# Semaphore bookkeeping for the rope-table load of a macaron MoE–attention–MoE kernel, and each engine's waits before the attention phase

A Trainium2 kernel in raw Bass, reviewed for correctness before it was run.

## The reference

~~~python
import numpy as np
import jax
import jax.numpy as jnp
def _softmax(x, axis=-1):
    return jax.nn.softmax(x, axis=axis)
def _gelu(x):
    return jax.nn.gelu(x, approximate=True)
def _silu(x):
    return jax.nn.silu(x)
def _sigmoid(x):
    return jax.nn.sigmoid(x)
def _layernorm(x, axis=-1, eps=1e-05):
    m = jnp.mean(x, axis=axis, keepdims=True)
    v = jnp.var(x, axis=axis, keepdims=True)
    return (x - m) / jnp.sqrt(v + eps)
def _scatter_add(tgt, idx, src, axis=0):
    return tgt.at[idx].add(src)
def _segment_sum(src, seg, n):
    return jax.ops.segment_sum(src, seg, n)
kernel_name = 'mk_macaron_d1_jaxref_r8_c119d0'
def setup_inputs(seed: int=0):
    np.random.seed(seed)
    _w = jnp.asarray
    def _L0_attn_setup():
        import jax, jax.numpy as jnp
        import numpy as np
        import math
        B, S, HID = (2, 256, 256)
        NH = 16
        QK_NOPE, QK_ROPE, KV_RANK, Q_RANK, V_DIM = (64, 64, 64, 64, 64)
        Q_HEAD = QK_NOPE + QK_ROPE
        ROPE_BASE = 10000.0
        FACTOR = 40.0
        BETA_FAST, BETA_SLOW = (32.0, 1.0)
        ORIG_MAX = 512
        MSCALE = 0.707
        SOFTMAX_SCALE = Q_HEAD ** (-0.5)
        def yarn_get_mscale(scale, mscale=1.0):
            if scale <= 1:
                return 1.0
            return 0.1 * mscale * math.log(scale) + 1.0
        def yarn_cos_sin(seq_len, dim):
            exponents = np.arange(0, dim, 2, dtype=np.float64) / dim
            freq_extra = 1.0 / ROPE_BASE ** exponents
            freq_inter = 1.0 / (FACTOR * ROPE_BASE ** exponents)
            def corr_dim(num_rot):
                return dim * math.log(ORIG_MAX / (num_rot * 2 * math.pi)) / (2 * math.log(ROPE_BASE))
            low = max(math.floor(corr_dim(BETA_FAST)), 0)
            high = min(math.ceil(corr_dim(BETA_SLOW)), dim - 1)
            if low == high:
                high = high + 0.001
            ramp = np.clip((np.arange(dim // 2, dtype=np.float64) - low) / (high - low), 0.0, 1.0)
            inv_freq_mask = 1.0 - ramp
            inv_freq = freq_inter * (1.0 - inv_freq_mask) + freq_extra * inv_freq_mask
            t = np.arange(seq_len, dtype=np.float64)
            freqs = np.outer(t, inv_freq)
            msc = yarn_get_mscale(FACTOR, MSCALE) / yarn_get_mscale(FACTOR, 0.0)
            emb = np.concatenate([freqs, freqs], axis=-1)
            return (jnp.asarray(np.cos(emb) * msc, jnp.float32), jnp.asarray(np.sin(emb) * msc, jnp.float32))
        def rms_norm(x, w, eps=1e-06):
            xf = x.astype(jnp.float32)
            var = jnp.mean(xf * xf, axis=-1, keepdims=True)
            return (xf * jax.lax.rsqrt(var + eps)).astype(x.dtype) * w
        def rotate_half(x):
            x1, x2 = jnp.split(x, 2, axis=-1)
            return jnp.concatenate([-x2, x1], axis=-1)
        def apply_rope(x, cos, sin):
            b, h, s, d = x.shape
            x = x.reshape(b, h, s, d // 2, 2).transpose(0, 1, 2, 4, 3).reshape(b, h, s, d)
            return x * cos + rotate_half(x) * sin
        key = jax.random.key(seed)
        ks = jax.random.split(key, 8)
        sc = 0.02
        return {'hidden_states': jax.random.normal(ks[0], (B, S, HID), jnp.float32), 'wq_a': jax.random.normal(ks[1], (HID, Q_RANK), jnp.float32) * sc, 'q_a_norm_w': jnp.ones((Q_RANK,), jnp.float32), 'wq_b': jax.random.normal(ks[2], (Q_RANK, NH * Q_HEAD), jnp.float32) * sc, 'wkv_a': jax.random.normal(ks[3], (HID, KV_RANK + QK_ROPE), jnp.float32) * sc, 'kv_a_norm_w': jnp.ones((KV_RANK,), jnp.float32), 'wkv_b': jax.random.normal(ks[4], (KV_RANK, NH * (QK_NOPE + V_DIM)), jnp.float32) * sc, 'wo': jax.random.normal(ks[5], (NH * V_DIM, HID), jnp.float32) * sc}
    _L0_attn_in = _L0_attn_setup()
    def _L0_ffn_setup():
        import jax, jax.numpy as jnp
        import numpy as np
        NUM_EXPERTS = 8
        TOP_K = 2
        EMB = 256
        MLP = 512
        B, S = (4, 128)
        key = jax.random.key(seed)
        ks = jax.random.split(key, 5)
        scale_x = 1.0
        return {'x': jax.random.normal(ks[0], (B, S, EMB), dtype=jnp.float32), 'gate_kernel': jax.random.normal(ks[1], (EMB, NUM_EXPERTS), dtype=jnp.float32) / np.sqrt(EMB), 'w0_kernel': jax.random.normal(ks[2], (NUM_EXPERTS, EMB, MLP), dtype=jnp.float32) / np.sqrt(EMB), 'w1_kernel': jax.random.normal(ks[3], (NUM_EXPERTS, EMB, MLP), dtype=jnp.float32) / np.sqrt(EMB), 'wo_kernel': jax.random.normal(ks[4], (NUM_EXPERTS, MLP, EMB), dtype=jnp.float32) / np.sqrt(MLP)}
    _L0_ffn_in = _L0_ffn_setup()
    _d = {'L0_attn_hidden_states': _L0_attn_in['hidden_states'], 'L0_attn_wq_a': _L0_attn_in['wq_a'], 'L0_attn_q_a_norm_w': _L0_attn_in['q_a_norm_w'], 'L0_attn_wq_b': _L0_attn_in['wq_b'], 'L0_attn_wkv_a': _L0_attn_in['wkv_a'], 'L0_attn_kv_a_norm_w': _L0_attn_in['kv_a_norm_w'], 'L0_attn_wkv_b': _L0_attn_in['wkv_b'], 'L0_attn_wo': _L0_attn_in['wo'], 'L0_ffn_gate_kernel': _L0_ffn_in['gate_kernel'], 'L0_ffn_w0_kernel': _L0_ffn_in['w0_kernel'], 'L0_ffn_w1_kernel': _L0_ffn_in['w1_kernel'], 'L0_ffn_wo_kernel': _L0_ffn_in['wo_kernel']}
    _x0 = _d['L0_attn_hidden_states']
    _d['L0_attn_hidden_states'] = jax.random.normal(jax.random.fold_in(jax.random.key(seed), 1), (4, 512, 256), dtype=_x0.dtype)
    del _x0
    return _d
def reference(L0_attn_hidden_states, L0_attn_wq_a, L0_attn_q_a_norm_w, L0_attn_wq_b, L0_attn_wkv_a, L0_attn_kv_a_norm_w, L0_attn_wkv_b, L0_attn_wo, L0_ffn_gate_kernel, L0_ffn_w0_kernel, L0_ffn_w1_kernel, L0_ffn_wo_kernel):
    def _L0_attn_ref(hidden_states, wq_a, q_a_norm_w, wq_b, wkv_a, kv_a_norm_w, wkv_b, wo):
        import jax, jax.numpy as jnp
        import numpy as np
        import math
        B, S, HID = (2, 256, 256)
        NH = 16
        QK_NOPE, QK_ROPE, KV_RANK, Q_RANK, V_DIM = (64, 64, 64, 64, 64)
        Q_HEAD = QK_NOPE + QK_ROPE
        ROPE_BASE = 10000.0
        FACTOR = 40.0
        BETA_FAST, BETA_SLOW = (32.0, 1.0)
        ORIG_MAX = 512
        MSCALE = 0.707
        SOFTMAX_SCALE = Q_HEAD ** (-0.5)
        def yarn_get_mscale(scale, mscale=1.0):
            if scale <= 1:
                return 1.0
            return 0.1 * mscale * math.log(scale) + 1.0
        def yarn_cos_sin(seq_len, dim):
            exponents = np.arange(0, dim, 2, dtype=np.float64) / dim
            freq_extra = 1.0 / ROPE_BASE ** exponents
            freq_inter = 1.0 / (FACTOR * ROPE_BASE ** exponents)
            def corr_dim(num_rot):
                return dim * math.log(ORIG_MAX / (num_rot * 2 * math.pi)) / (2 * math.log(ROPE_BASE))
            low = max(math.floor(corr_dim(BETA_FAST)), 0)
            high = min(math.ceil(corr_dim(BETA_SLOW)), dim - 1)
            if low == high:
                high = high + 0.001
            ramp = np.clip((np.arange(dim // 2, dtype=np.float64) - low) / (high - low), 0.0, 1.0)
            inv_freq_mask = 1.0 - ramp
            inv_freq = freq_inter * (1.0 - inv_freq_mask) + freq_extra * inv_freq_mask
            t = np.arange(seq_len, dtype=np.float64)
            freqs = np.outer(t, inv_freq)
            msc = yarn_get_mscale(FACTOR, MSCALE) / yarn_get_mscale(FACTOR, 0.0)
            emb = np.concatenate([freqs, freqs], axis=-1)
            return (jnp.asarray(np.cos(emb) * msc, jnp.float32), jnp.asarray(np.sin(emb) * msc, jnp.float32))
        def rms_norm(x, w, eps=1e-06):
            xf = x.astype(jnp.float32)
            var = jnp.mean(xf * xf, axis=-1, keepdims=True)
            return (xf * jax.lax.rsqrt(var + eps)).astype(x.dtype) * w
        def rotate_half(x):
            x1, x2 = jnp.split(x, 2, axis=-1)
            return jnp.concatenate([-x2, x1], axis=-1)
        def apply_rope(x, cos, sin):
            b, h, s, d = x.shape
            x = x.reshape(b, h, s, d // 2, 2).transpose(0, 1, 2, 4, 3).reshape(b, h, s, d)
            return x * cos + rotate_half(x) * sin
        b, s, _ = hidden_states.shape
        q = rms_norm(hidden_states @ wq_a, q_a_norm_w) @ wq_b
        q = q.reshape(b, s, NH, Q_HEAD).transpose(0, 2, 1, 3)
        q_nope, q_pe = (q[..., :QK_NOPE], q[..., QK_NOPE:])
        ckv = hidden_states @ wkv_a
        compressed_kv, k_pe = (ckv[..., :KV_RANK], ckv[..., KV_RANK:])
        k_pe = k_pe.reshape(b, s, 1, QK_ROPE).transpose(0, 2, 1, 3)
        kv = rms_norm(compressed_kv, kv_a_norm_w) @ wkv_b
        kv = kv.reshape(b, s, NH, QK_NOPE + V_DIM).transpose(0, 2, 1, 3)
        k_nope, value_states = (kv[..., :QK_NOPE], kv[..., QK_NOPE:])
        cos, sin = yarn_cos_sin(s, QK_ROPE)
        cos, sin = (cos[None, None], sin[None, None])
        k_pe = jnp.broadcast_to(k_pe, (b, NH, s, QK_ROPE))
        q_pe = apply_rope(q_pe, cos, sin)
        k_pe = apply_rope(k_pe, cos, sin)
        query_states = jnp.concatenate([q_nope, q_pe], axis=-1)
        key_states = jnp.concatenate([k_nope, k_pe], axis=-1)
        attn = jnp.einsum('bhqd,bhkd->bhqk', query_states, key_states) * SOFTMAX_SCALE
        attn = jax.nn.softmax(attn.astype(jnp.float32), axis=-1).astype(query_states.dtype)
        out = jnp.einsum('bhqk,bhkd->bhqd', attn, value_states)
        out = out.transpose(0, 2, 1, 3).reshape(b, s, NH * V_DIM)
        return out @ wo
    def _L0_ffn_ref(x, gate_kernel, w0_kernel, w1_kernel, wo_kernel):
        import jax, jax.numpy as jnp
        import numpy as np
        NUM_EXPERTS = 8
        TOP_K = 2
        EMB = 256
        MLP = 512
        B, S = (4, 128)
        gate_logits = jnp.einsum('bsd,de->bse', x, gate_kernel)
        top_k_weights, top_k_indices = jax.lax.top_k(gate_logits, TOP_K)
        top_k_weights = jax.nn.softmax(top_k_weights.astype(jnp.float32), axis=-1).astype(x.dtype)
        one_hot = jax.nn.one_hot(top_k_indices, NUM_EXPERTS, dtype=x.dtype)
        combine = jnp.einsum('bsk,bske->bse', top_k_weights, one_hot)
        h0 = jnp.einsum('bsd,edm->bsem', x, w0_kernel)
        h1 = jnp.einsum('bsd,edm->bsem', x, w1_kernel)
        inter = jax.nn.silu(h0) * h1
        out = jnp.einsum('bse,bsem,emd->bsd', combine, inter, wo_kernel)
        return out
    x = L0_attn_hidden_states
    x = x + 0.5 * _L0_ffn_ref(_layernorm(x, axis=-1), L0_ffn_gate_kernel, L0_ffn_w0_kernel, L0_ffn_w1_kernel, L0_ffn_wo_kernel)
    x = x + _L0_attn_ref(_layernorm(x, axis=-1), L0_attn_wq_a, L0_attn_q_a_norm_w, L0_attn_wq_b, L0_attn_wkv_a, L0_attn_kv_a_norm_w, L0_attn_wkv_b, L0_attn_wo)
    x = x + 0.5 * _L0_ffn_ref(_layernorm(x, axis=-1), L0_ffn_gate_kernel, L0_ffn_w0_kernel, L0_ffn_w1_kernel, L0_ffn_wo_kernel)
    return x
_drawn_inputs = setup_inputs
def setup_inputs(seed=0):
    import zlib
    import numpy as np
    out = dict(_drawn_inputs(seed))
    spreads = {'L0_attn_q_a_norm_w': (1.0, 0.6), 'L0_attn_kv_a_norm_w': (1.0, 0.6)}
    factors = {'L0_attn_wq_a': 8.0,
     'L0_attn_wq_b': 8.0,
     'L0_attn_wkv_a': 4.701,
     'L0_attn_wkv_b': 5.221,
     'L0_attn_wo': 5.548}
    for name, (base, spread) in spreads.items():
        noise = np.random.default_rng([zlib.crc32(name.encode()), seed]).standard_normal(out[name].shape)
        drawn = base * np.exp(spread * noise) if base else spread * noise
        out[name] = jnp.asarray(drawn.astype(out[name].dtype))
    for name, factor in factors.items():
        out[name] = (out[name] * factor).astype(out[name].dtype)
    return out
~~~

## The kernel before

This version failed with a semaphore race:

~~~text
SemaphoreRace: SP (I-69) increments semaphore 100:const_in from 48 to 64 and is not ordered after Pool (I-1701)'s wait for it >= 48, which can be met by SP (I-54) (incremented it to 16), SP (I-56) (incremented it to 32), SP (I-57) (incremented it to 48) and also by SP (I-56) (incremented it to 32), SP (I-57) (incremented it to 48) and this update: on hardware the wait may pass after either.
~~~

Parts that the change does not touch are left out, as marked.

~~~python
import math
from contextlib import ExitStack
import numpy as np
import concourse.bass as bass
from concourse import mybir
F32 = mybir.dt.float32
F32R = mybir.dt.float32r
I32 = mybir.dt.int32
U32 = mybir.dt.uint32
ALU = mybir.AluOpType
ACT = mybir.ActivationFunctionType
AX = mybir.AxisListType
P = 128
B, S, D = 4, 512, 256
T = B * S
NT = T // P
GT = S // P
NG = NT // GT
KC = D // P
GROUPS = (((0, 2), (2, 2), (4, GT), (8, GT), (12, GT)), tuple((2 * g, 2) for g in range(NT // 2)))
GN = 2
E, TOPK, MLP = 8, 2, 512
MC = MLP // P
REGION = T + P
TILES = (T * TOPK + E * (P - 1)) // P
SPARE = TILES - T * TOPK // P
ROW = D + 2
SKIP = 1 << 20
WEXP = 2 * KC * MLP + MC * D
WPIECE = WEXP // 3
NH, HD, ROPE = 16, 64, 64
HALF = ROPE // 2
PAIRS = NH // 2
SCALE = (HD + ROPE) ** -0.5
NPAIR = B * PAIRS
LN_EPS, RMS_EPS = 1e-5, 1e-6
F32_SHARED = 13 * S + P
PT_WORDS = 10 * GT * P
F32R_SHARED = 8 * S + PT_WORDS + B * GT * HD + 4 * 3 * P
BY_ACT, BY_DVE = (2, 3, 6), (0, 1, 4, 5, 7)
AHEAD = 3
VALUE_BANKS = (7, 0, 1, 7)
# ... lines 43 to 55 left out
C_ID, C_UP, C_ONE = 0, P, 2 * P
C_IOTA = 3 * P
C_BASE = C_IOTA + E
C_J = C_BASE + E
C_STEP = C_J + TILES
C_HALF = C_STEP + NT
C_LAND = C_HALF + NT
C_KCOS = C_LAND + TILES
C_KSIN = C_KCOS + GT * HALF
C_COS = C_KSIN + GT * HALF
C_SIN = C_COS + S
C_ALL = C_SIN + S
def constants():
    c = np.zeros((P, C_ALL), np.float32)
    c[:, C_ID:C_ID + P] = np.eye(P)
    c[:, C_UP:C_UP + P] = np.triu(np.ones((P, P)), 1)
# ... lines 72 to 78 left out
    cos, sin = rope_tables()
    c[:, C_KCOS:C_KSIN] = cos.reshape(GT, P, HALF).transpose(1, 0, 2).reshape(P, -1)
    c[:, C_KSIN:C_COS] = sin.reshape(GT, P, HALF).transpose(1, 0, 2).reshape(P, -1)
    c[:, C_COS:C_SIN] = np.tile(cos.T, (4, 1))
    c[:, C_SIN:C_ALL] = np.tile(sin.T, (4, 1))
# ... lines 84 to 93 left out
def build(nc, x_in, wq_a, qn_w, wq_rope, wq_in, wkv_a, kvn_w, wk_in, wv_in, wo, gate, w0, w1, wout, const, ids_in, out):
    xs = nc.dram_tensor("rows_by_expert", [E * REGION + SPARE * P, ROW], F32, kind="Internal").ap()
    xd = nc.dram_tensor("x_after_moe", [T, D], F32, kind="Internal").ap()
    invd = nc.dram_tensor("inverse_sums", [NPAIR, 2 * S], F32, kind="Internal").ap()
    atd = nc.dram_tensor("attended_transposed", [B * PAIRS * P, S], F32, kind="Internal").ap()
    ctx = ExitStack()
    with ctx:
        def sb(name, shape, dt=F32):
            return ctx.enter_context(nc.sbuf_tensor(name, shape, dt))
        def sem(name):
            return ctx.enter_context(nc.semaphore(name))
        def sems(name, n):
            return [sem(f"{name}{k}") for k in range(n)]
        bank = [ctx.enter_context(nc.psum_tensor(f"bank{k}", [P, 512], F32)) for k in range(8)]
# ... lines 108 to 112 left out
        parts = sb("split_rows_and_inner", [P, 2 * (3 * D + MLP)], F32R)
        cst = sb("constants", [P, C_ALL])
        ids = sb("token_ids", [P, NT], I32)
        gate_sb = sb("gate_weights", [P, KC, E])
# ... lines 117 to 145 left out
        def split_area(t, at, shape):
            n = int(np.prod(shape))
            names = "abcd"[:len(shape)]
            return t[:, at:at + n].rearrange(f"p ({' '.join(names)}) -> p {' '.join(names)}", **dict(zip(names, shape)))
        ident = cst[:, C_ID:C_ID + P]
        iota_e = cst[:, C_IOTA:C_IOTA + E]
        region_at = cst[:, C_BASE:C_BASE + E]
        minus_half = cst[:, C_HALF:C_HALF + NT]
        kcos = cst[:, C_KCOS:C_KSIN].rearrange("p (t c) -> p t c", t=GT)
        ksin = cst[:, C_KSIN:C_COS].rearrange("p (t c) -> p t c", t=GT)
        qcos, qsin = cst[:, C_COS:C_SIN], cst[:, C_SIN:C_ALL]
        stats = tiny([GT, 6])
        mv = tiny([NT, 2])
# ... lines 159 to 248 left out
        xTr = [wvo[:, 0:KC * S // D, :].rearrange("p a n -> p (a n)").rearrange("p (c n) -> p c n", c=KC),
               area(F32_SHARED + PAIRS * S, [KC, S])]
        const_in, x_in_sem = sem("const_in"), sems("x_group_in", NG)
        attw_in, xd_copied = sem("attw_in"), sem("xd_copied")
        zrow_ready = sem("zrow_ready")
        own_v, own_a, own_p = sem("own_v"), sem("own_a"), sem("own_p")
# ... lines 255 to 290 left out
        att_ready, att_stored = sem("att_ready"), sems("att_stored", 2)
        attl_in = sems("attl_in", 2)
        wo_psum, x2_ready, out_stored = sem("wo_psum"), sem("x2_ready"), sems("out_stored", 2)
        block = ctx.enter_context(nc.Block())
        def expert_steps(eng, step):
            step(0, 0)
            for k in (1, 2, 3):
                step(0, k)
            with eng.Fori(1, TILES // 3 - 1) as i:
                for k in (1, 2, 3):
                    step(i, k)
            for k in (1, 2):
                step(TILES // 3 - 1, k)
        def among(p, *these):
            return isinstance(p, int) and p in these
        def group_rows(f, g):
            t, n = GROUPS[f][g]
            return rows0[:, t:t + n, :, :] if f == 0 else rows[g % 3][:, 0:n, :, :]
        def group_slots(f, g):
            return slot[f][g if f == 0 else g % 3]
        def tile(k):
            return k % 2, k // 2
        def query_bank(p, part):
            return bank[(7, 6, 3)[part]] if among(p, 0) else bank[7]
        def pT_place(par, k):
            return k + 2 * par if k < 2 else k + 2
        def wait_pT(eng, p, k):
            if k in BY_ACT:
                eng.wait_ge(pT_by_act, p * len(BY_ACT) + BY_ACT.index(k) + 1)
            else:
                eng.wait_ge(pT_by_dve, p * len(BY_DVE) + BY_DVE.index(k) + 1)
        def is_first(i, k):
            return isinstance(i, int) and (i, k) == (0, 0)
        def is_last(i, k):
            return isinstance(i, int) and 3 * i + k == TILES - 1
        @block.sync
        def _(sp):
            first = x_in[0].rearrange("(t p) d -> p t d", p=P)
            sp.dma_start(cst[:, 0:C_KCOS], const[:, 0:C_KCOS]).then_inc(const_in, 16)
            sp.dma_start(xall[:, 0:GN, :], first[:, 0:GN, :]).then_inc(x_in_sem[0], 16)
            sp.dma_start(ids[:, :], ids_in).then_inc(const_in, 16)
            sp.dma_start(gate_sb[:, :, :], gate.rearrange("(c p) e -> p c e", p=P)).then_inc(const_in, 16)
            sp.dma_start(xall[:, GN:GT, :], first[:, GN:GT, :]).then_inc(x_rest_in, 16)
            for g in range(1, NG):
                sp.dma_start(xall[:, g * GT:(g + 1) * GT, :],
                             x_in[g].rearrange("(t p) d -> p t d", p=P)).then_inc(x_in_sem[g], 16)
            def load_tables():
                sp.dma_start(cst[:, C_KCOS:C_ALL], const[:, C_KCOS:C_ALL]).then_inc(const_in, 16)
                sp.dma_start(wproj[:, :, 0:2 * HD], wkv_a.rearrange("(c p) n -> p c n", p=P)).then_inc(attw_in, 16)
                sp.dma_start(wproj[:, :, 2 * HD:3 * HD], wq_a.rearrange("(c p) n -> p c n", p=P)).then_inc(attw_in, 16)
                for k in range(2):
                    rows_ = slice(k * HD, (k + 1) * HD)
                    sp.dma_start(norm_w[rows_, 0:1], qn_w.rearrange("(p a) -> p a", a=1)).then_inc(attw_in, 16)
                    sp.dma_start(norm_w[rows_, 1:2], kvn_w.rearrange("(p a) -> p a", a=1)).then_inc(attw_in, 16)
                sp.dma_start(kvn_row[:, :], kvn_w.rearrange("(a n) -> a n", a=1).to_broadcast([HD, HD])).then_inc(attw_in, 16)
            def load_head_weights():
                for k in range(2):
                    sp.dma_start(rope_w[k * HD:(k + 1) * HD].rearrange("p a h n -> p (a h n)"), wq_rope).then_inc(attw_in, 16)
                for to, w in ((qnT, wq_in), (knT, wk_in), (vT, wv_in)):
                    sp.dma_start(to.rearrange("p h n -> p (h n)"), w).then_inc(attw_in, 16)
            def load_output_weights():
                sp.dma_start(stage_o, wo.rearrange("(h v) n -> v h n", v=HD)).then_inc(attw_in, 16)
            def load_expert(f, e):
                to = wraw[:, bass.ds(e % 2, 1), :].rearrange("p a n -> p (a n)")
                for at, w, chunks, n in ((0, w0, KC, MLP), (KC * MLP, w1, KC, MLP), (2 * KC * MLP, wout, MC, D)):
                    sp.dma_start(to[:, at:at + chunks * n].rearrange("p (c n) -> p c n", c=chunks),
                                 w[bass.ds(e, 1)].rearrange("a (c p) n -> p (a c) n", p=P)).then_inc(w_in[f], 16)
            load_expert(0, 0)
            load_expert(0, 1)
            sp.dma_start(xd, x_in.rearrange("b s d -> (b s) d")).then_inc(xd_copied, 16)
            load_tables()
            load_output_weights()
            sp.wait_ge(zrow_ready, 2)
            for k in range(SPARE):
                at = E * REGION + k * P
                sp.dma_start(xs[at:at + P, :], zrow[:, :]).then_inc(tails_zeroed[0], 16)
            def moe(f):
                sp.wait_ge(tables_ready[f], 1)
                for e in range(E // 2):
                    n = sp.value_load(cnt_i[0:1, e:e + 1], min_val=0, max_val=T)
                    sp.dma_start(xs[bass.ds(n + e * REGION, P), :], zrow[:, :]).then_inc(tails_zeroed[f], 16)
                sp.wait_ge(tails_zeroed[f], 16 * (E if f else E + SPARE))
                if f == 0:
                    sp.wait_ge(scattered[0][0], 16 * NT * TOPK)
                else:
                    for u in range(3):
                        sp.wait_ge(scattered[1][u], 16 * GN * TOPK * ((NT // GN + 2 - u) // 3))
                sp.wait_ge(tables_ready[f], 2)
                def load_rows(t, v, again):
                    at = sp.value_load(row_tab[0:1, bass.ds(t, 1)], min_val=0, max_val=E * REGION + (SPARE - 1) * P)
                    if again:
                        sp.wait_ge(tag_sb[f], t - 2)
                    sp.dma_start(xslot[v], xs[bass.ds(at, P), :]).then_inc(slots_in[f][v], 16)
                load_rows(0, 0, False)
                load_rows(1, 1, False)
# ... lines 386 to 469 left out
        def _(pool):
# ... lines 471 to 483 left out
            def add_results(f, dst):
# ... lines 485 to 492 left out
                for t in range(TILES):
# ... lines 494 to 510 left out
                    if t + 1 < TILES:
                        with pool.If(e > 0):
                            outer_low(e)
            pool.wait_ge(const_in, 48)
            for g, (t, n) in enumerate(GROUPS[0]):
                pool.wait_ge(veps_ready[0], g + 1)
# ... lines 517 to 542 left out
                    nc.gpsimd.tensor_tensor(ql[par][hh][rows_], rope[rows_], qh[par][hh][rows_].bitcast(F32),
                                            ALU.subtract).then_inc(rope_low, 1)
                pool.wait_ge(rope_low, p * 2 + 2)
            def multiply(p, par):
                if p > 1:
                    pool.wait_ge(att_stored[par], p // 2 * 16)
                pool.wait_ge(inv_in[par], (p // 2 + 1) * 32)
                pool.wait_ge(raw_sb, p + 1)
                nc.gpsimd.tensor_tensor(att[par], raw[par], inv[par], ALU.mult).then_inc(att_ready, 1)
            def root_rows(g):
                pool.wait_ge(veps_ready[1], g + 2)
                root(1, 0, GT)
            def root_first(half):
                pool.wait_ge(veps_ready[1], half + 1)
                root(1, 2 * half, 2)
            def root_latents(g):
                pool.wait_ge(var2_ready, g + 1)
                nc.gpsimd.tensor_tensor(rrms, rvar, minus_half[:, 0:GT * 2].rearrange("p (a b) -> p a b", a=GT),
                                        ALU.pow).then_inc(rms_ready, 1)
            own = Steps(pool, own_p)
            G = nc.gpsimd
            def norm_tiles(g):
                pool.wait_ge(rstd_ready[1], g + 2)
                for j in range(GT):
                    x = xprep[g % 2][:, j, :]
                    ins = G.tensor_scalar(x, x, mv[:, j:j + 1, 0:1].rearrange("p a b -> p (a b)"),
                                          rstd[:, j:j + 1], ALU.subtract, ALU.mult)
                ins.then_inc(xn_ready[1], 1)
            def turn_keys(g):
                pool.wait_ge(proj_sb, g * 2 + 2)
                for n, (x, table) in enumerate(((HD, kcos), (HD + 1, ksin), (HD + 1, kcos), (HD, ksin))):
                    own.step(G.tensor_tensor(rt[n], proj[:, :, x:2 * HD:2], table, ALU.mult))
            def scale_keys(g):
                own.settle()
                pool.wait_ge(k_low, g * 3)
                for at in (0, 2 * HD):
                    G.tensor_tensor(keys[:, :, at:at + HALF], rt[0], rt[1], ALU.subtract)
                    G.tensor_tensor(keys[:, :, at + HALF:at + HD], rt[2], rt[3], ALU.add)
                pool.wait_ge(rms_ready, g + 1)
                for k in range(2):
                    G.tensor_tensor(cqn[:, :, k * HD:(k + 1) * HD], proj[:, :, 2 * HD:3 * HD],
                                    rrms[:, :, 1:2].to_broadcast([P, GT, HD]), ALU.mult)
                G.tensor_tensor(keys[:, :, HD:2 * HD], proj[:, :, 0:HD],
                                rrms[:, :, 0:1].to_broadcast([P, GT, HD]), ALU.mult).then_inc(keys_ready, 1)
            def keep_values(g):
                pool.wait_ge(keys_ready, g + 1)
                nc.gpsimd.tensor_copy(values[:, g, :, :], keys[:, :, HD:2 * HD]).then_inc(v_kept, 1)
            pool.wait_ge(const_in, 64)
            root_first(0)
            root_first(1)
            pool.wait_ge(folded_w, 2)
            pool.wait_ge(wa_ready, 1)
            load_weights(0, 0)
            root_rows(1)
            root_latents(0)
            pool.wait_ge(fold_psum, 6)
            keep_values(0)
            load_weights(1, 1)
            rope_sum(0)
            rope_lower(0, 0)
            load_weights(2, 0)
            def pair(p, par):
                b, j = p // PAIRS + 1, p % PAIRS
                if p == 0:
                    rope_sum(1)
                if p > 1:
                    multiply(p - 2, par)
                if p + 3 < NPAIR:
                    load_weights(p + 3, 1 - par)
                if p + 1 < NPAIR:
                    rope_lower(p + 1, 1 - par)
                if b < B and j == 0 and b > 1:
                    root_rows(b)
                    norm_tiles(b)
                if b < B and j == 3:
                    root_latents(b)
                    turn_keys(b)
                if b < B and j == 4:
                    scale_keys(b)
                    keep_values(b)
                if p + 2 < NPAIR:
                    rope_sum(p + 2)
            for p in range(NPAIR):
                pair(p, p % 2)
            multiply(NPAIR - 2, 0)
            multiply(NPAIR - 1, 1)
            for g in range(2):
                pool.wait_ge(veps_ready[2], g + 1)
                root(2, 0, GN)
            for g in range(NT // GN):
                scatter(1, g, (0,))
                if g + 2 < NT // GN:
                    pool.wait_ge(veps_ready[2], g + 3)
                    root(2, 0, GN)
                scatter(1, g, (1,))
# ... lines 638 to 641 left out
        def _(act):
# ... lines 643 to 676 left out
                for piece in range(3):
                    split_high(0, e, piece)
            def moe(f):
                def xt_high(t, v):
                    act.wait_ge(xt_psum[f], t + 1)
                    nc.scalar.copy(xTh[:, v, :, :].rearrange("p c n -> p (c n)"), bank[0][:, 0:D]).then_inc(xth_sb[f], 1)
                def it_high(t):
                    act.wait_ge(it_psum[f], t + 1)
                    nc.scalar.copy(interTh[:, :, :].rearrange("p c n -> p (c n)"), bank[6][:, :]).then_inc(ith_sb[f], 1)
                def step(i, k):
                    t = i * 3 + k
                    if is_first(i, k):
                        xt_high(0, 0)
                    else:
                        e = act.value_load(split_tab[0:1, bass.ds(t, 1)], min_val=0, max_val=E - 1)
                        it_high(t - 1)
                    act.wait_ge(h0_psum[f], t + 1)
                    nc.scalar.activation(gated, bank[4][:, :], ACT.Silu).then_inc(silu_ready[f], 1)
                    if not is_last(i, k):
                        xt_high(t + 1, (k + 1) % 3)
                    if not is_first(i, k):
                        with act.If(e > 0):
                            act.wait_ge(w_in[f], e * 48 + 48)
                            split_high(f, e, 0)
                            split_high(f, e, 1)
                            act.wait_ge(y_psum[f], t)
                            split_high(f, e, 2)
                act.wait_ge(tables_ready[f], 2)
                expert_steps(act, step)
                it_high(TILES - 1)
            moe(0)
            def rows_out(g, c, b):
                act.wait_ge(xn_psum[1], g * 2 + c + 1)
                if c == 0 and g > 0:
                    act.wait_ge(var2_ready, g)
                nc.scalar.copy(xnT[:, c, :], bank[b][:, :]).then_inc((xn_sb0, xn_sb1)[c][1], 1)
            def latents_out(g, half, b):
                act.wait_ge(proj_psum, g * 2 + half + 1)
                act.wait_ge(keys_ready, g)
                nc.scalar.copy(proj[:, 2 * half:2 * half + 2, :].rearrange("p t n -> p (t n)"), bank[b][:, 0:6 * HD]).then_inc(proj_sb, 1)
            def squares(g):
                act.wait_ge(proj_sb, g * 2 + 2)
                nc.scalar.activation(psq[:, :, 0:3:2, :], proj.rearrange("p t (a n) -> p t a n", a=3)[:, :, 0:3:2, :],
                                     ACT.Square).then_inc(squares_sb, 1)
            def high_keys(g, n, b):
                act.wait_ge(kT_psum, g * 3 + n + 1)
                nc.scalar.copy((kEh, cq, kOh)[n][:, g, :], bank[b][:, :]).then_inc(k_high, 1)
            act.wait_ge(attw_in, 16 * 13)
            act.wait_ge(scaled_w, 1)
            for k in range(2):
                act.wait_ge(fold_psum, k + 1)
                src = bank[4 + k][:, :].rearrange("p (a h n) -> p a h n", a=4, h=2)
                for hh in range(2):
                    last = nc.scalar.activation(wpair[:, 4 * k:4 * k + 4, 2, (1 - hh) * HD:(2 - hh) * HD], src[:, :, hh, :],
                                                ACT.Copy, scale=norm_w[:, 0:1])
                last.then_inc(folded_w, 1)
            def value_weights(k, b):
                act.wait_ge(fold_psum, 2 + k + 1)
                nc.scalar.activation(wvo[:, 2 * k:2 * k + 2, :].rearrange("p a n -> p (a n)"), bank[b][:, :],
                                     ACT.Copy, scale=norm_w[:, 1:2]).then_inc(folded_v, 1)
            rows_out(0, 0, 0)
            for half in range(2):
                latents_out(0, half, 2 + half)
            squares(0)
            for k, b in enumerate(VALUE_BANKS):
                value_weights(k, b)
            for n, b in ((0, 4), (1, 6), (2, 5)):
                high_keys(0, n, b)
            def exp(s, k, par, first):
                hh, qt = tile(k % 8)
                act.wait_ge(max_ready, s + 1)
                if not first:
                    act.wait_ge(pT_psum, s - 3)
                nc.scalar.activation(prob[k % 4], bank[k % 4][:, :], ACT.Exp,
                                     bias=negmax[:, k % 8:k % 8 + 1],
                                     accum_out=psum[par][:, hh * GT + qt:hh * GT + qt + 1]).then_inc(exp_ready, 1)
            def copy_pT(p, par, k):
                act.wait_ge(pT_psum, p * 8 + k + 1)
                if k == 2 and not among(p, 0):
                    act.wait_ge(o_psum, p)
                nc.scalar.copy(pT[:, pT_place(par, k), :, :],
                               bank[4 + k % 2][:, :].rearrange("p (c n) -> p c n", c=GT)).then_inc(pT_by_act, 1)
            def queries_latent(p, par, hh):
                act.wait_ge(qz_psum, p + 1)
                rows_ = (slice(HD, P), slice(0, HD))[hh]
                nc.scalar.copy(qh[par][hh][rows_], query_bank(p, 2)[rows_, :]).then_inc(qz_high, 1)
            def queries_rope(p, par, hh):
                act.wait_ge(rope_ready, p + 1)
                rows_ = (slice(0, HD), slice(HD, P))[hh]
                nc.scalar.copy(qh[par][hh][rows_], rope[rows_]).then_inc(rope_high, 1)
            def take_inverse(p):
                act.wait_ge(invT_psum, p + 1)
                act.wait_ge(inv_stored, p * 16)
                nc.scalar.copy(invT, bank[7][0:8, 0:P]).then_inc(invT_sb, 1)
            def pair(p, par):
# ... lines 772 to 832 left out
        def _(dve):
            own = Steps(dve, own_v)
            V = nc.vector
# ... lines 836 to 909 left out
            def tables(f):
# ... lines 911 to 914 left out
                own.step(V.tensor_tensor(over, cnt.unsqueeze(2).to_broadcast([P, E, NT]),
                                         cst[:, C_STEP:C_STEP + NT].unsqueeze(1).to_broadcast([P, E, NT]), ALU.is_gt))
                own.settle()
                own.step(V.tensor_reduce(ntile, over, AX.X, ALU.add))
# ... lines 919 to 922 left out
                own.settle()
                own.step(V.tensor_tensor(ge_tab, cst[:, C_J:C_J + TILES].unsqueeze(2).to_broadcast([P, TILES, E]),
                                         tend.unsqueeze(1).to_broadcast([P, TILES, E]), ALU.is_ge))
                own.settle()
# ... lines 927 to 931 left out
                own.settle()
                own.step(V.tensor_tensor(tfirst, cst[:, C_J:C_J + TILES], tfirst, ALU.subtract))
                own.step(V.tensor_scalar(trow, texp, float(REGION), None, ALU.mult))
                own.settle()
# ... lines 936 to 939 left out
                own.settle()
                own.step(V.tensor_tensor(land_tab, alone, cst[:, C_LAND:C_LAND + TILES], ALU.add))
                own.step(V.tensor_copy(row_tab, trow))
                own.step(V.tensor_copy(exp_tab, texp))
# ... lines 944 to 1001 left out
                        xt_low(t + 1, (k + 1) % 3)
                    multiply(t)
                    keep_tag(t, k)
                    if not is_first(i, k):
                        with dve.If(e > 0):
                            split_low(f, e, 0)
                        scale(t - 1, i, (k - 1) % 3)
                        with dve.If(e > 0):
                            split_low(f, e, 1)
                if f == 0:
                    for piece in range(3):
                        split_low(0, 0, piece)
                second_lows()
                dve.wait_ge(tables_ready[f], 2)
                expert_steps(dve, step)
                it_low(TILES - 1)
                scale(TILES - 1, TILES // 3 - 1, (TILES - 1) % 3)
            def first_stats(g):
                t, n = GROUPS[0][g]
                dve.wait_ge(x_rest_in if g == 1 else x_in_sem[t // GT], 16)
                ln_stats(xall[:, t:t + n, :], t, n, veps_ready[0])
            def norm_first(g):
                t, n = GROUPS[0][g]
                dve.wait_ge(rstd_ready[0], g + 1)
                ln_rows(0, g, xall[:, t:t + n, :], t)
            groups = len(GROUPS[0])
            own.step(V.memset(zero8, 0.0))
            first_stats(0)
            dve.wait_ge(const_in, 48)
            own.step(V.tensor_copy(rank_ops[:, 0:2 * P], cst[:, C_UP:C_UP + 2 * P]))
            own.step(V.tensor_scalar(carry, iota_e, 0.0, None, ALU.mult))
            norm_first(0)
            first_stats(1)
            xt_out(0, 0, xTr[0])
            norm_first(1)
            first_stats(2)
            for g in range(groups):
                if 0 < g < groups - 1:
                    norm_first(g + 1)
                choose(0, g)
                if g + 1 < groups:
                    xt_out(0, g + 1, xTr[0])
                if g + 3 < groups:
                    first_stats(g + 3)
                find_slots(0, g)
            tables(0)
            moe(0)
            dve.wait_ge(const_in, 64)
            dve.wait_ge(attw_in, 16 * 13)
            own.step(V.tensor_scalar(norm_w[:, 0:1], norm_w[:, 0:1], SCALE, None, ALU.mult))
            own.settle()
            V.tensor_tensor(knT, knT, kvn_row[:, :].unsqueeze(1).to_broadcast([HD, NH, HD]), ALU.mult).then_inc(scaled_w, 1)
            for two in range(2):
                src = rope_w[:, :, :, two:ROPE:2]
                for hh in range(2):
                    at = hh * HD
                    V.tensor_scalar(wpair[:, :, 0, at + two * HALF:at + (two + 1) * HALF], src[:, :, hh, :],
                                    norm_w[:, 0:1], None, ALU.mult)
                    last = V.tensor_scalar(wpair[:, :, 1, at + (1 - two) * HALF:at + (2 - two) * HALF], src[:, :, hh, :],
                                           norm_w[:, 0:1], -1.0 if two else 1.0, ALU.mult, ALU.mult)
            last.then_inc(wa_ready, 1)
            def row_stats(g, tiles):
                if 0 in tiles:
                    dve.wait_ge(x_in_sem[g % 2], (g // 2 + 2) * 16)
                    dve.wait_ge(xn_ready[1], g + 1)
                for j in tiles:
                    own.step(V.bn_stats(stats[:, j, :], xprep[g % 2][:, j, :]))
            def row_variance(g):
                own.settle()
                for j in range(GT):
                    own.step(V.bn_aggr(mv[:, j:j + 1, :].rearrange("p a b -> p (a b)"), stats[:, j, :]))
                own.settle()
                V.tensor_scalar(veps[:, 0:GT], mv[:, 0:GT, 1:2].rearrange("p a b -> p (a b)"),
                                LN_EPS, None, ALU.add).then_inc(veps_ready[1], 1)
            def norm_tiles(g, tiles):
                dve.wait_ge(rstd_ready[1], g + (2 if g > 0 or GT - 1 in tiles else 1))
                for j in tiles:
                    x = xprep[g % 2][:, j, :]
                    ins = V.tensor_scalar(x, x, mv[:, j:j + 1, 0:1].rearrange("p a b -> p (a b)"),
                                          rstd[:, j:j + 1], ALU.subtract, ALU.mult)
                ins.then_inc(xn_ready[1], 1)
            def latent_variance(g):
                dve.wait_ge(squares_sb, g + 1)
                own.step(V.tensor_reduce(ssq, psq[:, :, 0:3:2, :], AX.X, ALU.add))
                own.settle()
                V.tensor_scalar(rvar, ssq, 1.0 / HD, RMS_EPS, ALU.mult, ALU.add).then_inc(var2_ready, 1)
            def turn_keys(n):
                x, table = ((HD, kcos), (HD + 1, ksin), (HD + 1, kcos), (HD, ksin))[n]
                own.step(V.tensor_tensor(rt[n], proj[:, :, x:2 * HD:2], table, ALU.mult))
            def sum_keys(g):
                own.settle()
                dve.wait_ge(v_kept, g)
                for at in (0, 2 * HD):
                    own.step(V.tensor_tensor(keys[:, :, at:at + HALF], rt[0], rt[1], ALU.subtract))
                    own.step(V.tensor_tensor(keys[:, :, at + HALF:at + HD], rt[2], rt[3], ALU.add))
            def scale_latents(g):
# ... lines 1098 to 1259 left out
        def _(pe):
# ... lines 1261 to 1289 left out
            def keep_busy(count, b, at=C_COS, columns=S):
                for n in range(count):
                    mm(bank[b][:, 0:columns], ident, cst[:, at:at + columns], start=True, stop=True)
            def moe(f):
                def xt(i, k, c):
# ... lines 1295 to 1345 left out
                    pe.wait_ge(wlo_ready[f], e * 2 + 2)
                    pe.wait_ge(outer_low_ready[f], e + 1)
                    hidden(t, k % 3, at, 0, inner)
                    hidden(t, k % 3, at, 1, next_rows)
                def three(i, first):
                    t = i * 3
                    e1 = expert_of(t + 1)
                    at1 = weights_of(e1)
                    if not first:
                        outer(t - 1, weights_of(expert_of(t - 1)))
                    both_hidden(i, 1, e1, at1)
                    at0 = weights_of(expert_of(t))
                    e2 = expert_of(t + 2)
                    at2 = weights_of(e2)
                    outer(t, at0)
                    both_hidden(i, 2, e2, at2)
                    if not (isinstance(i, int) and i == TILES // 3 - 1):
                        e3 = expert_of(t + 3)
                        at3 = weights_of(e3)
                        outer(t + 1, at1)
                        both_hidden(i, 3, e3, at3)
                    else:
                        outer(t + 1, at1)
                        for c in range(MC):
                            inner_transpose(t + 2, c)
                        outer(t + 2, at2)
                pe.wait_ge(tables_ready[f], 2)
                for c in range(KC):
                    xt(0, 0, c)
                e0 = expert_of(0)
                both_hidden(0, 0, e0, weights_of(e0))
                three(0, True)
                with pe.Fori(1, TILES // 3 - 1) as i:
                    three(i, False)
                three(TILES // 3 - 1, False)
            groups = len(GROUPS[0])
            pe.wait_ge(const_in, 48)
            xn_transpose(0, 0)
            for g in range(groups):
                logits(0, g)
                if g + 1 < groups:
                    xn_transpose(0, g + 1)
                ranks(0, g)
            counts(0)
            pe.wait_ge(scattered[0][0], 16 * (NT * TOPK - 4))
            keep_busy(6, 4, C_ID, 3 * P)
            moe(0)
            pe.wait_ge(const_in, 64)
            pe.wait_ge(attw_in, 16 * 13)
            keep_busy(2, 3)
            pe.wait_ge(scaled_w, 1)
            for h in range(NH):
                for k in range(2):
                    last = mm(bank[4 + h // 8][k * HD:(k + 1) * HD, (h % 8) * HD:(h % 8 + 1) * HD], qnT[:, h, :], knT[:, h, :],
                              start=True, stop=True)
                if h % 8 == 7:
                    last.then_inc(fold_psum, 1)
            keep_busy(8, 3)
            def fold_values(k, b):
                for h in range(4 * k, 4 * k + 4):
                    last = mm(bank[b][(h % 2) * HD:(h % 2 + 1) * HD, (h // 2 % 2) * D:(h // 2 % 2 + 1) * D], vT[:, h, :], stage_o[:, h, :],
                              start=True, stop=True)
                last.then_inc(fold_psum, 1)
            def turn_rows(g, c, b):
                pe.wait_ge(xn_ready[1], g + 2)
                for j in range(GT):
                    last = tr(bank[b][:, j * P:(j + 1) * P], xprep[g % 2][:, j, c * P:(c + 1) * P], ident)
                last.then_inc(xn_psum[1], 1)
            def turn_first():
                for half in range(2):
                    pe.wait_ge(xn_ready[1], half + 1)
                    for c in range(KC):
                        for j in (2 * half, 2 * half + 1):
                            last = tr(bank[c][:, j * P:(j + 1) * P], xprep[0][:, j, c * P:(c + 1) * P], ident)
                        if half == 1:
                            last.then_inc(xn_psum[1], 1)
            def project(g, half, b):
                pe.wait_ge(xn_sb0[1], g + 1)
                pe.wait_ge(xn_sb1[1], g + 1)
                for j in range(2):
                    for c in range(KC):
                        last = mm(bank[b][:, j * 3 * HD:(j + 1) * 3 * HD],
                                  xnT[:, c, (2 * half + j) * P:(2 * half + j + 1) * P], wproj[:, c, :], start=(c == 0), stop=(c == KC - 1))
                last.then_inc(proj_psum, 1)
            def turn_keys(g, n, b):
                pe.wait_ge(keys_ready, g + 1)
                for j in range(GT):
                    src = (keys[:, j, 0:P], cqn[:, j, :], keys[:, j, HD:HD + P])[n]
                    last = tr(bank[b][:, j * P:(j + 1) * P], src, ident)
                last.then_inc(kT_psum, 1)
            turn_first()
            for half in range(2):
                project(0, half, 2 + half)
            for k, b in enumerate(VALUE_BANKS):
                if k == 3:
                    pe.wait_ge(folded_v, 1)
# ... lines 1442 to 1601 left out
def kernel(**inputs):
    import concourse.bacc as bacc
    from concourse.bass_utils import run_bass_kernel_spmd
    nc = bacc.Bacc("TRN2", target_bir_lowering=False, num_devices=1)
    const, ids = constants()
    arrays = {name: np.ascontiguousarray(a) for name, a in inputs_in_order(inputs).items()}
    arrays["const_tables"], arrays["token_ids_in"] = const, ids
    args = [nc.dram_tensor(n, a.shape, mybir.dt.from_np(a.dtype), kind="ExternalInput").ap() for n, a in arrays.items()]
    out = nc.dram_tensor("out", (B, S, D), F32, kind="ExternalOutput").ap()
# ... lines 1611 to 1614 left out
~~~

## The change

The load of the cos/sin tables moves off `const_in` and onto `attw_in`, the semaphore that already counts the attention weights. `const_in` then ends at 48, the value that the early waits of Pool, DVE and PE ask for. Every compute engine that enters the attention phase makes one wait for all fourteen loads on `attw_in`, and the separate waits for `const_in` at 64 go away.

~~~diff
--- before.py
+++ after.py
@@ -334,9 +334,9 @@
             for g in range(1, NG):
                 sp.dma_start(xall[:, g * GT:(g + 1) * GT, :],
                              x_in[g].rearrange("(t p) d -> p t d", p=P)).then_inc(x_in_sem[g], 16)
             def load_tables():
-                sp.dma_start(cst[:, C_KCOS:C_ALL], const[:, C_KCOS:C_ALL]).then_inc(const_in, 16)
+                sp.dma_start(cst[:, C_KCOS:C_ALL], const[:, C_KCOS:C_ALL]).then_inc(attw_in, 16)
                 sp.dma_start(wproj[:, :, 0:2 * HD], wkv_a.rearrange("(c p) n -> p c n", p=P)).then_inc(attw_in, 16)
                 sp.dma_start(wproj[:, :, 2 * HD:3 * HD], wq_a.rearrange("(c p) n -> p c n", p=P)).then_inc(attw_in, 16)
                 for k in range(2):
                     rows_ = slice(k * HD, (k + 1) * HD)
@@ -586,9 +586,9 @@
                                 rrms[:, :, 0:1].to_broadcast([P, GT, HD]), ALU.mult).then_inc(keys_ready, 1)
             def keep_values(g):
                 pool.wait_ge(keys_ready, g + 1)
                 nc.gpsimd.tensor_copy(values[:, g, :, :], keys[:, :, HD:2 * HD]).then_inc(v_kept, 1)
-            pool.wait_ge(const_in, 64)
+            pool.wait_ge(attw_in, 16 * 14)
             root_first(0)
             root_first(1)
             pool.wait_ge(folded_w, 2)
             pool.wait_ge(wa_ready, 1)
@@ -720,9 +720,9 @@
                                      ACT.Square).then_inc(squares_sb, 1)
             def high_keys(g, n, b):
                 act.wait_ge(kT_psum, g * 3 + n + 1)
                 nc.scalar.copy((kEh, cq, kOh)[n][:, g, :], bank[b][:, :]).then_inc(k_high, 1)
-            act.wait_ge(attw_in, 16 * 13)
+            act.wait_ge(attw_in, 16 * 14)
             act.wait_ge(scaled_w, 1)
             for k in range(2):
                 act.wait_ge(fold_psum, k + 1)
                 src = bank[4 + k][:, :].rearrange("p (a h n) -> p a h n", a=4, h=2)
@@ -1045,10 +1045,9 @@
                     first_stats(g + 3)
                 find_slots(0, g)
             tables(0)
             moe(0)
-            dve.wait_ge(const_in, 64)
-            dve.wait_ge(attw_in, 16 * 13)
+            dve.wait_ge(attw_in, 16 * 14)
             own.step(V.tensor_scalar(norm_w[:, 0:1], norm_w[:, 0:1], SCALE, None, ALU.mult))
             own.settle()
             V.tensor_tensor(knT, knT, kvn_row[:, :].unsqueeze(1).to_broadcast([HD, NH, HD]), ALU.mult).then_inc(scaled_w, 1)
             for two in range(2):
@@ -1389,10 +1388,9 @@
             counts(0)
             pe.wait_ge(scattered[0][0], 16 * (NT * TOPK - 4))
             keep_busy(6, 4, C_ID, 3 * P)
             moe(0)
-            pe.wait_ge(const_in, 64)
-            pe.wait_ge(attw_in, 16 * 13)
+            pe.wait_ge(attw_in, 16 * 14)
             keep_busy(2, 3)
             pe.wait_ge(scaled_w, 1)
             for h in range(NH):
                 for k in range(2):
~~~

## The check

The check is the build for the chip, then a run in the instruction-level simulator with its race detector on. The run must end, and the outputs must be finite and agree with the reference within bounds. The ways it can end:

A. it passes
B. a data race: two accesses to the same memory (SBUF, PSUM or DRAM) that nothing orders, a PSUM bank conflict among them
C. a semaphore race: a wait that different increments can meet, or an increment or clear that is not ordered with a wait and can change what the wait sees
D. deadlock or hang: instructions wait on each other for ever, whether the build finds the cycle, the simulator stops, or the run times out
E. NaN or inf turns up in an output or on the way
F. wrong values: finite, but they differ from the reference by more than the check allows
G. a read of memory that was never written or still holds another tile's data, or an access out of bounds
H. the build refuses the kernel: no space, an operand or instruction that the hardware rules do not allow, or a check of the builder such as low-precision accumulation
I. the chip stops the program with an error

## The review, before the run

**const_in after the change.** Three DMAs remain on it: `const[:, 0:C_KCOS]`, `ids` and `gate_sb`. They total 48. The visible waits on Pool, DVE and PE are all `wait_ge(const_in, 48)`, so each needs every increment. The three visible waits for 64 are replaced or removed, so the reported race is closed.

**attw_in count.** `load_tables` issues 1 table, 2 `wproj`, 4 `norm_w` and 1 `kvn_row`, which is 8. `load_output_weights` adds 1. `load_head_weights` adds 2 `rope_w` and 3 for `qnT`, `knT`, `vT`, which is 5. The total is 14, or 224. All four visible waits ask for `16 * 14`, so no subset can meet them.

**Table readers.** Pool and DVE `turn_keys` (`kcos`, `ksin`) and PE `keep_busy(2, 3)`, which defaults to `C_COS`, all follow the 224 wait. The earlier `keep_busy(6, 4, C_ID, 3 * P)` reads columns 0..383, covered by the first load. `C_LAND`, `C_HALF` and `C_STEP` lie below `C_KCOS`. Safe.

**New deadlock from Pool waiting for head weights.** Pool's next step is `root_first(0)`, which waits for `veps_ready[1]`. The visible DVE code raises that only after DVE's own wait on all of `attw_in`. Pool was already held behind those loads, so no new cycle appears.

**x_in_sem reuse.** `x_in_sem[0]` and `[1]` go from 16 to 32 and then to 48 for the attention rows. SP reaches those loads after `tables_ready[0]`, which DVE raises after its waits for 16. Safe against the waits for 16.

**Layouts and numerics.** No address, shape or arithmetic changes.

**Other partial waits of the kind just repaired.** The earlier run stopped at I-69, one of SP's first loads, so later semaphores may never have been judged. The detector does not treat DMAs from one issuing engine as completing in order: it accepted that I-56, I-57 and I-69 could count before I-54. The Trainium skill's page on DMA says the same of two DMAs in flight on one semaphore.

The least trusted line is on PE, before the first MoE: `pe.wait_ge(scattered[0][0], 16 * (NT * TOPK - 4))`. With NT = 16 and TOPK = 2 it asks for 448. SP's `sp.wait_ge(scattered[0][0], 16 * NT * TOPK)` shows that the semaphore's total is 512, from 32 scatters.

So 28 of 32 completions satisfy PE. The last four scatters are probably one top-k choice of the last group's four tiles. Nothing visible makes Pool wait for earlier scatters before issuing these, and phase 0 scatters from `rows0`, which gives each tile its own place and needs no reuse wait. Nothing makes them wait for PE's wait either.

The 29th increment, 448 to 464, is therefore unordered with PE's wait. Scatters 1..28 meet that wait, and so do 2..29. This has the shape of the reported fault. The wait only times the warm-up matmuls and guards no data, but the quoted message concerns the semaphore alone. The total wait on SP is unambiguous; this one is not.

A second suspect is `w_in[0]`. `load_expert(0, 0)` and `load_expert(0, 1)` put six increments on it back to back. A wait for 48 in the omitted first split would be ambiguous, while a wait for 96 would not. For later experts, `w_in[f], e * 48 + 48` is sound only if SP orders the load of e+1 after expert e has landed. That code is not shown.

`slots_in`, `att_stored`, `attl_in`, `inv_in` and `out_stored` are split per slot or parity, which suits their partial counts. `tails_zeroed` is waited on at its total.

The change is right for `const_in`, but it leaves a partial-count wait elsewhere. It passes only if omitted code orders the last four scatters or the detector orders Pool's DMAs.

A 0.21, B 0.05, C 0.65, D 0.03, E 0.01, F 0.03, G 0.01, H 0.01, I 0.00

Forecast: C

## The result

The version failed with a semaphore race.

~~~text
SemaphoreRace: PE (I-12622) waits for semaphore $143 scattered0_0 >= 448, which can be met by Pool (I-1711) (incremented it to 16), Pool (I-1714) (incremented it to 32), Pool (I-1717) (incremented it to 48), Pool (I-1720) (incremented it to 64), Pool (I-1727) (incremented it to 80), Pool (I-1730) (incremented it to 96), Pool (I-1733) (incremented it to 112), Pool (I-1736) (incremented it to 128), Pool (I-1743) (incremented it to 144), Pool (I-1746) (incremented it to 160), Pool (I-1749) (incremented it to 176), Pool (I-1752) (incremented it to 192), Pool (I-1755) (incremented it to 208), Pool (I-1758) (incremented it to 224), Pool (I-1761) (incremented it to 240), Pool (I-1764) (incremented it to 256), Pool (I-1769) (incremented it to 272), Pool (I-1772) (incremented it to 288), Pool (I-1775) (incremented it to 304), Pool (I-1778) (incremented it to 320), Pool (I-1781) (incremented it to 336), Pool (I-1784) (incremented it to 352), Pool (I-1787) (incremented it to 368), Pool (I-1790) (incremented it to 384), Pool (I-1795) (incremented it to 400), Pool (I-1798) (incremented it to 416), Pool (I-1801) (incremented it to 432), Pool (I-1804) (incremented it to 448) and also by Pool (I-1727) (incremented it to 80), Pool (I-1730) (incremented it to 96), Pool (I-1733) (incremented it to  [cut]
~~~

## The repair

A later version passed the same check. Against the failing version:

~~~diff
--- before.py
+++ after.py
@@ -1380,19 +1380,19 @@
             groups = len(GROUPS[0])
             pe.wait_ge(const_in, 48)
             xn_transpose(0, 0)
             for g in range(groups):
                 logits(0, g)
                 if g + 1 < groups:
                     xn_transpose(0, g + 1)
                 ranks(0, g)
             counts(0)
-            pe.wait_ge(scattered[0][0], 16 * (NT * TOPK - 4))
+            pe.wait_ge(wlo_ready[0], 2)
             keep_busy(6, 4, C_ID, 3 * P)
             moe(0)
             pe.wait_ge(attw_in, 16 * 14)
             keep_busy(2, 3)
             pe.wait_ge(scaled_w, 1)
             for h in range(NH):
                 for k in range(2):
                     last = mm(bank[4 + h // 8][k * HD:(k + 1) * HD, (h % 8) * HD:(h % 8 + 1) * HD], qnT[:, h, :], knT[:, h, :],
                               start=True, stop=True)
~~~

## Why

**The fault.** One line of PE, which the change does not touch, causes it:

`pe.wait_ge(scattered[0][0], 16 * (NT * TOPK - 4))`

With `NT` = 16 and `TOPK` = 2 this asks for 16 × 28 = 448. SP waits for the whole of the same semaphore with `sp.wait_ge(scattered[0][0], 16 * NT * TOPK)`, which is 512. So 32 Pool DMAs each add 16, and PE asks for 28 of them.

A wait on a count does not say which 28. The tool's first set is Pool I-1711 to I-1804: 28 increments, the last of which brings the semaphore to 448.

The second set starts at I-1727, which is the fifth increment, and then the message is cut. Without I-1711, I-1714, I-1717 and I-1720, the listed increments make 24 × 16 = 384. Reaching 448 takes four more, and only the last four of the 32 remain. If the cut text drops nothing else, the second set is increments 5 to 32.

The runs of instruction numbers between wider gaps (4, 4, 8, 8, then 4 before the count reaches 448) fit `GROUPS[0]`, whose groups hold 2, 2, 4, 4 and 4 tiles, with `TOPK` scatters per tile. On that reading the missing first four are the first group's, and the last four belong to the last group.

Two different sets meet the wait, so passing it does not tell PE which 28 scatters are counted. The detector rejects that whether or not anything relies on it.

**The change itself.** It did what it set out to do. `const_in` now ends at 48, `attw_in` at 14 × 16 = 224, and the run no longer stops at `const_in`. The scatter wait stands unchanged in the previous version, where the run stopped at the `const_in` message.

**The repair.** It is one line:

`pe.wait_ge(wlo_ready[0], 2)`

This removes the partial count of scatter DMAs. The only wait for `scattered[0][0]` left in the printed code is SP's wait for the total of 512, which needs every increment.

The new wait is on a semaphore that PE uses in its expert code too: `pe.wait_ge(wlo_ready[f], e * 2 + 2)`, which is 2 for expert 0. The name and the DVE calls `split_low(0, 0, piece)` suggest that DVE raises it. Those calls follow `tables(0)` and stand before DVE's expert loop.

This cures the message and does not merely hide it, because the ambiguous wait is gone. In the printed code the old wait only set the moment of `keep_busy(6, 4, C_ID, 3 * P)`, whose operands are `ident` and constant columns 0 to 383, already covered by `pe.wait_ge(const_in, 48)`. The printed code shows no earlier use of bank 4; the later version, with the new wait in that place, passed. Every line of the repair concerns this fault.

Waiting for 512 on PE would also be unambiguous, but it could start the warm-up later than the wait for 448 did (not run).

**Not settled.** The cut message hides the full second set. The body of phase 0's `scatter` is left out, so which top-k choice or tiles the last four carry is open. Also open is why the tool chose a set without the first four rather than, say, increments 2 to 29.

## On a chip

Probably no harm beyond timing: each DMA engine adds its own share to the count, so the wait can pass at 448 of the 512 whichever scatters the increments come from, even before 28 of them are complete; the code directly behind it multiplies loaded constants into bank 4, while the wait that guards the scattered rows is SP's for the full 512. This rests on the printed code; the skill page "DMA: Bandwidth & Descriptors" does describe stale reads when DMAs in flight share one semaphore and data depends on a partial count, but no such dependence is visible here.

## The review in hindsight

The review was right. The deciding step was to compare PE's 448 with the 512 that SP shows to be the total: "So 28 of 32 completions satisfy PE." It also asked whether Pool or PE ordered the last scatters, found nothing visible that did, and used the earlier message to see that the detector does not order the increments of one semaphore by DMAs of one issuing engine by their issue alone. From the fact that the earlier run had stopped at an early load it drew the useful conclusion that "later semaphores may never have been judged".

Two details differ from the run. The review's example of a second set, "and so do 2..29", is not the one the tool printed, which drops the first four increments. The second suspect, `w_in[0]`, was stated as conditional on omitted code. The repaired version leaves `w_in` as it was and passes, so the check has no objection there.

## What to carry to other kernels

After one partial-count wait is repaired, list every other wait on a semaphore that several DMAs raise, and compare the value it asks for with the total that can be in flight. The detector stopped at one message in each failing run here, so a repaired message says nothing of the waits behind it. A wait that only times warm-up work is judged by the same rule as one that guards data. Tie it to a semaphore value that only one set of increments can meet, such as the total of all increments; a count that the engine waits for anyway must be checked in the same way.
